# A change to a kernel

A Trainium2 kernel in raw Bass. Each change is traced through the code before it is run; then its result is given, and at the end why.

## The inputs

From the reference program:

~~~python
kernel_name = 'mk_hybrid_d2_jaxref_r8_54d479'
~~~

The reference program's inputs, by name, type and shape:

~~~text
L0_attn_a_x: float32 [4, 1024, 128]
L0_attn_a_qkv_w: float32 [128, 384]
L0_attn_a_qkv_b: float32 [384]
L0_attn_a_proj_w: float32 [128, 128]
L0_attn_a_proj_b: float32 [128]
L0_attn_b_W_A: float32 [128, 128]
L0_attn_b_W_B: float32 [128, 128]
L0_attn_b_W_C: float32 [128, 128]
L0_ffn_Wr: float32 [128, 32]
L0_ffn_br: float32 [32]
L0_ffn_Wg_s: float32 [128, 64]
L0_ffn_bg_s: float32 [64]
L0_ffn_Wu_s: float32 [128, 64]
L0_ffn_bu_s: float32 [64]
L0_ffn_Wd_s: float32 [64, 128]
L0_ffn_bd_s: float32 [128]
L0_ffn_Wg: float32 [32, 128, 64]
L0_ffn_bg: float32 [32, 64]
L0_ffn_Wu: float32 [32, 128, 64]
L0_ffn_bu: float32 [32, 64]
L0_ffn_Wd: float32 [32, 64, 128]
L0_ffn_bd: float32 [32, 128]
L1_attn_a_norm_scale: float32 [128]
L1_attn_a_in_w: float32 [128, 512]
L1_attn_a_in_b: float32 [512]
L1_attn_a_conv_w: float32 [4, 256]
L1_attn_a_conv_b: float32 [256]
L1_attn_a_xproj_w: float32 [256, 96]
L1_attn_a_dt_w: float32 [64, 256]
L1_attn_a_dt_b: float32 [256]
L1_attn_a_A_log: float32 [256, 16]
L1_attn_a_D: float32 [256]
L1_attn_a_out_w: float32 [256, 128]
L1_attn_a_out_b: float32 [128]
L1_attn_b_Wq: float32 [128, 64]
L1_attn_b_Wk: float32 [128, 64]
L1_attn_b_Wv: float32 [128, 128]
L1_attn_b_Wo: float32 [128, 128]
L1_attn_b_Wi: float32 [128, 8]
L1_attn_b_bi: float32 [8]
L1_attn_b_Wf: float32 [128, 8]
L1_attn_b_bf: float32 [8]
L1_attn_b_outnorm_w: float32 [8, 16]
L1_attn_b_Wdown: float32 [128, 128]
L1_ffn_gate_w: float32 [8, 128]
L1_ffn_w1: float32 [8, 128, 128]
L1_ffn_w2: float32 [8, 128, 128]
L1_ffn_w3: float32 [8, 128, 128]
L1_ffn_w1s: float32 [1, 128, 128]
L1_ffn_w2s: float32 [1, 128, 128]
L1_ffn_w3s: float32 [1, 128, 128]
~~~

## The kernel

This version passes the check below. Parts that the changes do not touch are left out, as marked.

~~~python
import concourse.bass as bass
from concourse import mybir
from contextlib import ExitStack
FP32 = mybir.dt.float32
FP32R = mybir.dt.float32r
BF16 = mybir.dt.bfloat16
ALU = mybir.AluOpType
ACT = mybir.ActivationFunctionType
AX = mybir.AxisListType
P = 128
NB, NT, C = 4, 1024, 128
SPB = NT // P
TILES = NB * SPB
SUP = 4
NSUP = TILES // SUP
W = SUP * P
# ... lines 17 to 22 left out
SSM_N, SSM_R, SSM_K = 16, 64, 4
# ... lines 24 to 31 left out
def build(nc, A, out, order=ORDER):
    ctx = ExitStack()
    with ctx:
        def sem(name):
            return ctx.enter_context(nc.semaphore(name))
        def sb(name, shape, dt=FP32, where=ctx):
            return where.enter_context(nc.sbuf_tensor(name, shape, dt))
        X = sb("X", [P, TILES, C])
        ident = sb("ident", [P, P])
        identb = sb("identb", [P, P], BF16)
        settle_cell = sb("settle_cell", [P, 1])
        ln_stats = sb("ln_stats", [P, SUP, 6])
        ln_mv = sb("ln_mv", [P, SUP, 2])
# ... lines 45 to 50 stand in the diff
        sel1 = sb("sel1", [3 * E1, E1, P], BF16)
        gate1_w = sb("gate1_w", [P, E1])
        sel0 = sb("sel0", [3 * E0, PAIRS, P], BF16)
# ... lines 54 to 61 left out
        lin_qkv_b = sb("lin_qkv_b", [P, 3 * C])
        lin_proj_w = sb("lin_proj_w", [P, C])
        lin_proj_b = sb("lin_proj_b", [P, C])
# ... lines 65 to 71 stand in the diff
        ssm_A_log = sb("ssm_A_log", [P, 2, SSM_N])
        ssm_norm = sb("ssm_norm", [P, 1])
        ssm_in_b = sb("ssm_in_b", [P, 4])
        ssm_conv_w = sb("ssm_conv_w", [P, 2, SSM_K])
        ssm_conv_b = sb("ssm_conv_b", [P, 2])
        ssm_dt_b = sb("ssm_dt_b", [P, 2])
        ssm_D = sb("ssm_D", [P, 2])
# ... lines 79 to 97 left out
        for blk in range(2):
# ... lines 99 to 133 left out
        rnn = {n: sb("rnn_" + n, shape, FP32, inner) for n, shape in (
            ("u", [P, 3]), ("v", [P, 3]), ("raw", [P, 3]), ("sq", [P, 3]), ("norm", [P, 3]), ("norm1", [P, 3]), ("inv", [P, 3]),
            ("isig", [P, 3]), ("ones", [P, P]), ("wT", [P, 3, P]), ("CT", [P, P]), ("xT", [P, 2, W]), ("U", [P, NB, SPB, P]),
            ("carry", [P, NB, P + 1]), ("L", [P, 10, P]), ("R", [P, 13, P]), ("G", [P, SPB, P]))}
        inner.close()
        region.close()
# ... lines 140 to 151 stand in the diff
            ("brows", [2, P], FP32), ("bcols", [P, 2], FP32), ("if_pad", [P, 2, 32], FP32), ("qk_pad", [P, 2, 2, P], FP32),
            ("ones", [P, P], BF16), ("indf", [P, MH], FP32), ("ind", [P, MH], BF16), ("head", [P, MH], FP32), ("heads", [P, 2, P], FP32), ("blocks", [P, 4], FP32),
            ("causal", [P, P], BF16), ("later", [P, 2], FP32), ("restart", [P, NT], FP32),
            ("xT", [P, NB * NT], FP32), ("gate", [P, NB * NT], FP32),
            ("i", [P, NT], FP32), ("f", [P, NT], FP32), ("e", [P, NT], FP32), ("u", [P, NT], FP32), ("l", [P, NT], FP32),
            ("m", [P, NT], FP32),
            ("part", [P, NT], BF16), ("a3", [P, NT], BF16), ("b3", [P, NT], BF16), ("mprev", [P, CHUNKS], FP32),
# ... lines 159 to 184 left out
        ln_rstd_done = sem("ln_rstd_done")
        xn_ready = sem("xn_ready")
        xn_turned = sem("xn_turned")
# ... lines 188 to 202 left out
        p_turned, p_wT, p_vec, p_raw, p_sq, p_sum, p_norm, p_sigma, p_scaled = (
            sem("p_" + n) for n in (
# ... lines 205 to 208 left out
                "norm",
                "sigma",
                "scaled"))
        r_bx, r_u, r_step, r_stepped, r_pow, r_power, r_jump, r_carried, r_out, r_add = (
            sem("r_" + n) for n in (
                "bx", "u",
                "step", "stepped",
# ... lines 216 to 226 stand in the diff
             "soft",
             "delta", "du",
             "bb", "bc",
             "bs",
             "da",
             "dbu",
# ... lines 233 to 239 stand in the diff
         g_c, g_oT, g_oTused, g_o, g_um, g_t, g_T, g_state, g_post, g_sq, g_pow, g_y, g_down, g_add) = (sem("g_" + n) for n in (
             "const",
             "ind",
             "pconst",
             "bias",
# ... lines 245 to 288 left out
        def setup_pool(e):
# ... lines 290 to 308 left out
            e.sem_inc(consts_ready, 1)
        def setup_scalar(e):
            e.wait_ge(st_loaded, 16 * 12)
            for k in range(3):
                nc.scalar.activation(f0_hi[:, k, :, :], st0[:, k, :, :], ACT.Copy).then_inc(hi_split, 1)
                kk = I0 if k == 2 else P
                nn = P if k == 2 else I0
                nc.scalar.activation(f0s_hi[0:kk, k, 0:nn], st0s[0:kk, k, 0:nn], ACT.Copy).then_inc(hi_split, 1)
            for k in range(3):
                nc.scalar.activation(f1_hi[:, k, :, :], st1[:, k, :, :], ACT.Copy).then_inc(hi_split, 1)
            e.wait_ge(loaded, 16 * n_loads[0])
            nc.scalar.activation(bd_parts[:, 0, :], bd_raw[:, :], ACT.Copy).then_inc(bd_step, 1)
        def setup_vector(e):
            for k in range(3):
                e.wait_ge(hi_split, 2 * k + 1)
                nc.vector.tensor_tensor(f0_lo[:, k, :, :], st0[:, k, :, :], f0_hi[:, k, :, :].bitcast(FP32),
                                        ALU.subtract).then_inc(lo_split, 1)
# ... lines 326 to 328 left out
                nc.vector.tensor_tensor(f0s_lo[0:kk, k, 0:nn], st0s[0:kk, k, 0:nn], f0s_hi[0:kk, k, 0:nn].bitcast(FP32),
                                        ALU.subtract).then_inc(lo_split, 1)
            for k in range(3):
                e.wait_ge(hi_split, 7 + k)
                nc.vector.tensor_tensor(f1_lo[:, k, :, :], st1[:, k, :, :], f1_hi[:, k, :, :].bitcast(FP32),
                                        ALU.subtract).then_inc(lo_split, 1)
            e.wait_ge(bd_step, 1)
            nc.vector.tensor_tensor(bd_rest[:, :], bd_raw[:, :], bd_parts[:, 0, :], ALU.subtract).then_inc(bd_step, 1)
# ... lines 337 to 339 left out
            nc.vector.tensor_tensor(bd_parts[:, 2, :], bd_rest[:, :], bd_parts[:, 1, :], ALU.subtract).then_inc(bd_step, 1)
# ... lines 341 to 356 left out
        def load_more(e):
            load(e, lin_qkv_w[:, :], A["L0_attn_a_qkv_w"])
            load(e, lin_qkv_b[:, :], row(A["L0_attn_a_qkv_b"]).to_broadcast([P, 3 * C]))
            load(e, lin_proj_w[:, :], A["L0_attn_a_proj_w"])
            load(e, lin_proj_b[:, :], row(A["L0_attn_a_proj_b"]).to_broadcast([P, C]))
            for k, n in enumerate("ABC"):
                load(e, rnn_w[:, k, :], A["L0_attn_b_W_" + n])
            a = "L1_attn_a_"
# ... lines 365 to 371 stand in the diff
            load(e, ssm_out_b[:, :], row(A[a + "out_b"]).to_broadcast([P, C]))
            a2 = "L1_attn_b_"
            for k, n in enumerate(("Wq", "Wk")):
# ... lines 375 to 378 left out
            for k, n in enumerate("if"):
                load(e, ml_if_w[:, k, :], A[a2 + "W" + n])
                load(e, ml_if_b[k:k + 1, :], row(A[a2 + "b" + n]))
            load(e, ml_norm_w[:, :], A[a2 + "outnorm_w"].rearrange("(a h) d -> a (h d)", a=1).to_broadcast([P, C]))
            load(e, ml_down_w[:, :], A[a2 + "Wdown"])
            load(e, ssm_A_log[:, :, :], A[a + "A_log"].rearrange("(k p) n -> p k n", p=P))
        def more_consts(step):
# ... lines 386 to 392 stand in the diff
            e.wait_ge(ln_stats_done, n + 1)
            settle(e)
            for k in range(SUP):
# ... lines 396 to 401 stand in the diff
            nc.gpsimd.tensor_tensor(ln_rstd[:, :], ln_var[:, :], minus_half[:, 0:SUP], ALU.pow).then_inc(ln_rstd_done, 1)
        def ln_vector_norm(e, n, i):
            e.wait_ge(ln_rstd_done, n + 1)
            e.wait_ge(xn_turned, n)
            for k in range(SUP):
                last = nc.vector.tensor_scalar(xn[:, k, :], X[:, bass.ds(i * SUP + k, 1), :], ln_mv[:, k, 0:1],
                                               ln_rstd[:, k:k + 1], ALU.subtract, ALU.mult)
            last.then_inc(xn_ready, 1)
        def ln_tensor(e, n, bank):
            e.wait_ge(xn_ready, n + 1)
            for k in range(SUP):
                last = nc.tensor.transpose(bank[:, k * P:(k + 1) * P], xn[:, k, :], ident[:, :])
            last.then_inc(xn_turned, 1)
# ... lines 415 to 454 left out
        GB, UB, WB, YB, MISC = banks[0:2], banks[2:4], banks[4:6], banks[6], banks[7]
# ... lines 456 to 519 left out
        def mlp_vector(e, m, ln0):
            D = mlp
            def prep(par, j, st):
# ... lines 523 to 527 left out
                elif st == 2:
# ... lines 529 to 533 left out
                    nc.vector.tensor_tensor(D["xl"][:, par, :], D["xT"][:, :], D["xh"][:, par, :].bitcast(FP32),
                                            ALU.subtract).then_inc(m_xs, 1)
                elif st in (4, 5):
# ... lines 537 to 541 left out
                    def split(w, rest, w3, E):
# ... lines 543 to 596 left out
                    nc.vector.tensor_tensor(D["gs"][:, b, :], GB[b][:, :], D["wb"][:, b, :], ALU.mult).then_inc(m_gs, 1)
            def front(par, j, q, mm, rr):
# ... lines 599 to 604 left out
                if m.kind == 0:
                    ins = nc.vector.scalar_tensor_tensor(dst, UB[b][0:K, :], bu_sb[0:K, q:q + 1], D["sil"][0:K, b, :],
                                                         ALU.add, ALU.mult)
                else:
                    ins = nc.vector.tensor_tensor(dst, UB[b][:, :], D["sil"][:, b, :], ALU.mult)
# ... lines 610 to 619 left out
            def finish(j, st):
                if st:
                    e.wait_ge(m_yt, j + (m.sup0 + 1))
                    at = bass.ds(j * SUP, SUP)
                    nc.vector.tensor_tensor(X[:, at, :], X[:, at, :], MISC[:, :].rearrange("p (k c) -> p k c", k=SUP),
                                            ALU.add).then_inc(m_xadd, 1)
# ... lines 626 to 631 left out
        def mlp_scalar(e, m, ln0):
            D = mlp
            def prep(par, j, st):
# ... lines 635 to 640 left out
                elif st == 3:
# ... lines 642 to 645 left out
                    if m.kind == 0:
                        nc.scalar.activation(D["aff"][0:E0, :], MISC[0:E0, :], ACT.Sigmoid,
                                             bias=router0_b[:, :]).then_inc(m_aff, 1)
# ... lines 649 to 670 left out
            def front(par, j, q, mm, rr):
                b, K, routed = (par * m.slots + q) % 2, m.width(q), q < m.routed
                if m.kind == 0:
                    e.wait_ge(m_gate, mm + 1)
                    ins = nc.scalar.activation(D["sil"][0:K, b, :], GB[b][0:K, :], ACT.Silu, bias=bg_sb[0:K, q:q + 1])
                elif routed:
                    e.wait_ge(m_gs, rr + (1 - m.spared))
                    ins = nc.scalar.activation(D["sil"][:, b, :], D["gs"][:, b, :], ACT.Silu)
                else:
                    e.wait_ge(m_gate, mm + 1)
                    ins = nc.scalar.activation(D["sil"][:, b, :], GB[b][:, :], ACT.Silu)
# ... lines 682 to 686 left out
            def finish(j, st):
                if st == 0:
                    e.wait_ge(m_down, (j + 1) * m.slots + (m.slot0 + CREDIT))
                    e.wait_ge(m_yt, j + m.sup0)
                    nc.scalar.activation(D["yT"][:, :], YB[:, :], ACT.Copy).then_inc(m_yT, 1)
# ... lines 692 to 704 left out
        def mlp_tensor(e, m, ln0):
            D = mlp
            E = E0 if m.kind == 0 else E1
# ... lines 708 to 771 left out
            def finish(j, st):
                if st:
                    e.wait_ge(m_yT, j + (m.sup0 + 1))
                    ready = 3 if m.kind == 1 and st == 1 else 2
                    e.wait_ge(m_wT, min(j + ready, NSUP) + m.sup0 if isinstance(j, int) else j + (m.sup0 + ready))
                    e.wait_ge(m_xadd, j + m.sup0)
                    for k in range(SUP):
                        last = nc.tensor.transpose(MISC[:, k * P:(k + 1) * P], D["yT"][:, k * P:(k + 1) * P], ident[:, :])
                    last.then_inc(m_yt, 1)
# ... lines 781 to 926 left out
                        lambda: nc.vector.tensor_scalar(D["norm1"][:, :], D["norm"][:, :], 1e-12, None, ALU.add),
# ... lines 928 to 947 left out
        def spectral_scalar(e, stage):
# ... lines 949 to 951 left out
            def half(n):
# ... lines 953 to 955 left out
                nc.scalar.activation(D["norm"][:, :], PW[1][:, 0:3], ACT.Sqrt).then_inc(p_norm, 1)
# ... lines 957 to 979 left out
        def rnn_vector(e, ln0):
# ... lines 981 to 990 left out
            for s in range(1, SPB):
                e.wait_ge(r_step, s)
                nc.vector.tensor_tensor(U[:, :, s, :], U[:, :, s, :], banks[3][:, :].rearrange("p (b j) -> p b j", b=NB),
                                        ALU.add).then_inc(r_stepped, 1)
            e.wait_ge(r_stepped, SPB - 1)
            nc.vector.tensor_copy(D["carry"][:, :, 1:P + 1], U[:, :, SPB - 1, :]).then_inc(r_carried, 1)
            for n in range(7):
# ... lines 998 to 1001 left out
                nc.vector.tensor_tensor(D["carry"][:, :, 1 + d:P + 1], D["carry"][:, :, 1 + d:P + 1],
                                        banks[3 + n % 2][:, 0:NB * (P - d)].rearrange("p (b j) -> p b j", b=NB),
                                        ALU.add).then_inc(r_carried, 1)
            for i in range(NSUP):
                e.wait_ge(r_out, i + 1)
                at = slice(i * SUP, (i + 1) * SUP)
                nc.vector.tensor_tensor(X[:, at, :], X[:, at, :], banks[5 + i % 2][:, :].rearrange("p (k c) -> p k c", k=SUP),
                                        ALU.add).then_inc(r_add, 1)
# ... lines 1010 to 1014 left out
        def rnn_scalar(e, ln0):
            D = rnn
            def stage(s, i, b, par):
                if s == 1:
                    e.wait_ge(xn_turned, i + (ln0 + 1))
                    e.wait_ge(r_bx, i - 1 if not isinstance(i, int) else max(i - 1, 0))
                    nc.scalar.activation(D["xT"][:, par, :], banks[0][:, :], ACT.Copy).then_inc(xT_ready, 1)
                elif s == 2:
                    e.wait_ge(r_bx, i + 1)
                    nc.scalar.activation(D["U"][:, :, :, :].rearrange("p b s j -> p (b s j)")[:, bass.ds(i * W, W)], banks[1 + par][:, :], ACT.Copy).then_inc(r_u, 1)
            spectral_scalar(e, stage)
            for n, (kind, k, _, _) in enumerate(RECIPES):
                e.wait_ge(r_pow, n + 1)
                dst = {"L": lambda: D["L"][:, LI[k], :], "R": lambda: D["R"][:, RI[k], :], "G": lambda: D["G"][:, k, :]}[kind]()
                nc.scalar.activation(dst, POWER_BANKS[n % 4][:, 0:P], ACT.Copy).then_inc(r_power, 1)
# ... lines 1030 to 1087 left out
                        nc.tensor.matmul(dst, U[:, b, s, :], D["CT"][:, :], start=True, stop=False)
                        last = nc.tensor.matmul(dst, carry[:, b, 0:P], D["G"][:, s + 1, :], start=False, stop=True)
                last.then_inc(r_out, 1)
# ... lines 1091 to 1103 stand in the diff
            def prepare(half, b, at, what):
                prep(what, b, half, at + PRODUCTS.get(what, 0))
            for piece in HALF0:
# ... lines 1107 to 1110 left out
            def body(b, is_first, last):
                for q in range(2 * SSM_N):
                    for ahead, piece in ((2, far), (1, front)) if lane == 2 else ((1, front), (2, far)):
                        if not (last and q + ahead >= 2 * SSM_N):
# ... lines 1115 to 1121 stand in the diff
                            prepare(1, b, b * 22 + 12, piece[0])
                    if not last:
                        for piece in HALF0:
                            if piece[lane] + SSM_N == q:
# ... lines 1126 to 1138 stand in the diff
        def ssm_vector(e, ln0):
            D = ssm
            def prep(what, b, half, at):
# ... lines 1142 to 1179 stand in the diff
                                                   ALU.subtract, ALU.subtract).then_inc(s_delta, 1)
# ... lines 1181 to 1222 stand in the diff
                    e.wait_ge(s_out, b * 2 + k + 1)
                    at = bass.ds(b * SPB + k * SUP, SUP)
# ... lines 1225 to 1233 stand in the diff
            ssm_order(e.Fori, 1, prep, nothing, nothing, back, finish, result)
        def evac_number(b, half, k):
            return 2 + k if started(b, half) else (b * 22 + (12 + k) if half else (b - 1) * 22 + (24 + k))
        def ssm_pool(e, ln0):
# ... lines 1238 to 1248 stand in the diff
                    nc.gpsimd.tensor_tensor(X[:, at, :], X[:, at, :], ssm_out_b[:, None, :].to_broadcast([P, SPB, C]),
                                            ALU.add).then_inc(s_pb, 1)
            def front(b, half, n):
                c = b * 2 + half
# ... lines 1253 to 1266 stand in the diff
            D = ssm
# ... lines 1268 to 1274 stand in the diff
                    nc.scalar.activation(D["xT"][:, :].rearrange("p (j s) -> p s j", s=SPB)[:, u * SUP:(u + 1) * SUP, :],
                                         PROD[u][:, :].rearrange("p (s j) -> p s j", s=SUP), ACT.Copy,
                                         scale=ssm_norm[:, :]).then_inc(s_evac, 1)
                elif what[0] == "h":
                    k = int(what[1])
                    if k == 0 and half == 1:
                        e.wait_ge(s_evac, at - 9)
                        nc.scalar.activation(D["hp"][:, 1, :, 0:SSM_K - 1], D["hp"][:, 0, :, W:W + SSM_K - 1], ACT.Copy)
                    ready(at)
                    nc.scalar.activation(D["hp"][:, half, k, SSM_K - 1:], PROD[k][:, :], ACT.Identity,
                                         bias=ssm_in_b[:, k:k + 1]).then_inc(s_evac, 1)
                elif what[0] == "g":
# ... lines 1287 to 1293 stand in the diff
                    ready(at)
                    nc.scalar.activation(D["cv"][:, half, k, :], PROD[k][:, :], ACT.Identity, bias=ssm_conv_b[:, k:k + 1]).then_inc(s_evac, 1)
                elif what == "silu":
                    e.wait_ge(s_evac, evac_number(b, half, 5) + 1)
                    nc.scalar.activation(D["cv"][:, half, :, :], D["cv"][:, half, :, :], ACT.Silu).then_inc(s_silu, 1)
                    nc.scalar.activation(D["gs"][:, half, :, :], D["gs"][:, half, :, :], ACT.Silu).then_inc(s_silu, 1)
                elif what == "ts":
                    ready(at)
# ... lines 1302 to 1309 stand in the diff
                    e.wait_ge(s_delta, c * 3)
                    nc.scalar.activation(D["zb"][:, k, :], PROD[k][:, :], ACT.Identity, bias=ssm_dt_b[:, k:k + 1]).then_inc(s_evac, 1)
                elif what == "soft":
                    e.wait_ge(s_evac, evac_number(b, half, 9) + 1)
                    for step, (dst, src, fn, scale, bias) in enumerate((
                            ("ez", "zb", ACT.Abs, 1.0, 0.0), ("ez", "ez", ACT.Exp, -1.0, 0.0),
                            ("uz", "ez", ACT.Identity, 1.0, 1.0), ("lz", "uz", ACT.Ln, 1.0, 0.0))):
                        for k in range(2):
                            if step:
                                e.wait_ge(s_soft, c * 8 + (2 * step - 1 + k))
                            nc.scalar.activation(D[dst][:, k, :], D[src][:, k, :], fn, scale=scale, bias=bias).then_inc(s_soft, 1)
# ... lines 1321 to 1327 stand in the diff
                if n == 0:
                    e.wait_ge(s_delta, c * 3 + 3)
                for blk in range(2):
                    u = c * UNITS + (2 * n + blk)
                    e.wait_ge(s_scan, u + (1 + RING - DA_RING))
                    nc.scalar.activation(DABANK[blk][:, :], D["delta"][:, half, blk, :], ACT.Exp,
                                         scale=D["negA"][:, blk, n:n + 1]).then_inc(s_da, 1)
            nc.scalar.preload_act_table(ACT.Ln)
            nc.scalar.activation(D["negA"][:, :, :], ssm_A_log[:, :, :], ACT.Exp).then_inc(s_const, 1)
            e.wait_ge(s_const, 7)
            ssm_order(e.Fori, 3, prep, far, front, nothing, nothing, nothing)
            e.sem_inc(xT_ready, NSUP)
        def ssm_tensor(e, ln0):
            D = ssm
            def free(b, half, k):
# ... lines 1343 to 1348 stand in the diff
                if k is None:
                    return
                if k < 0:
                    u = int(what[-1])
                    if not started(b, half):
                        e.wait_ge(s_evac, (b - 1) * 22 + (22 + u) - 1)
                    ln_tensor_to(e, b * 2 + u + ln0, PROD[u])
                    return
                free(b, half, k)
                xT = D["xT"][:, half * W:(half + 1) * W]
                if what[0] in "hg":
                    blk = int(what[1])
                    at_w = blk + (2 if what[0] == "g" else 0)
                    if what == "h0":
                        e.wait_ge(s_evac, evac_number(b, half, 0))
                    last = nc.tensor.matmul(PROD[blk][:, :], ssm_in_w[:, at_w * P:(at_w + 1) * P], xT, start=True, stop=True)
                elif what[0] == "c":
                    blk = int(what[1])
                    e.wait_ge(s_evac, evac_number(b, half, 1) + 1)
                    for tap in range(SSM_K):
                        last = nc.tensor.matmul(PROD[blk][:, :], D["diag"][:, blk, tap, :], D["hp"][:, half, blk, tap:tap + W],
                                                start=(tap == 0), stop=(tap == SSM_K - 1))
                elif what == "ts":
                    e.wait_ge(s_silu, c * 2 + 1)
                    for blk in range(2):
                        last = nc.tensor.matmul(PROD[0][0:SSM_R, :], ssm_xproj[:, blk, 0:SSM_R], D["cv"][:, half, blk, :],
# ... lines 1375 to 1381 stand in the diff
                    e.wait_ge(s_evac, evac_number(b, half, 6) + 1)
                    last = nc.tensor.matmul(PROD[blk][:, :], ssm_dt_w[:, blk * P:(blk + 1) * P], D["ts"][:, :], start=True, stop=True)
                last.then_inc(s_prod, 1)
            def ln_tensor_to(e, n, bank):
                e.wait_ge(xn_ready, n + 1)
                for k in range(SUP):
                    last = nc.tensor.transpose(bank[:, k * P:(k + 1) * P], xn[:, k, :], ident[:, :])
                last.then_inc(xn_turned, 1)
                e.sem_inc(s_prod, 1)
# ... lines 1391 to 1414 stand in the diff
                        s = k * SUP + t
                        for blk in range(2):
                            ins = nc.tensor.matmul(PROD[k][:, t * C:(t + 1) * C],
                                                   D["yb"][:, blk, :].rearrange("p (j s) -> p s j", s=SPB)[:, s, :],
                                                   ssm_out_w[:, blk, :], start=(blk == 0), stop=(blk == 1))
                    ins.then_inc(s_out, 1)
            e.wait_ge(s_const, 7)
# ... lines 1422 to 1453 left out
        def ml_vector(e, ln0):
# ... lines 1455 to 1468 left out
            nc.vector.tensor_copy(
                D["brows"][:, :].rearrange("p (b r h) -> p b r h", b=NB, h=MH)[:, :, 0:3, :],
                ml_if_b[:, None, None, :].to_broadcast([2, NB, 3, MH])).then_inc(g_const, 1)
# ... lines 1472 to 1476 left out
            nc.vector.reduce_sum(D["blocks"][:, :], ident[:, :].rearrange("p (h d) -> p h d", d=32), AX.X).then_inc(g_const, 1)
# ... lines 1478 to 1480 left out
            nc.vector.tensor_copy(D["heads"][:, :, :].rearrange("p g (h d) -> p (g h) d", d=32),
                                  D["head"][:, :, None].to_broadcast([P, MH, 32])).then_inc(g_ind, 1)
# ... lines 1483 to 1499 left out
            V.scalar_tensor_tensor(r["e"], r["u"], 1.0, r["e"], ALU.subtract, ALU.subtract).then_inc(g_rows, 1)
            e.wait_ge(g_rows, 11)
            V.scalar_tensor_tensor(r["l"], r["f"], 0.0, r["l"], ALU.min, ALU.subtract).then_inc(g_rows, 1)
            e.wait_ge(g_rows, 12)
            V.tensor_tensor(r["l"], r["l"], r["e"], ALU.add).then_inc(g_rows, 1)
            e.wait_ge(g_rows, 13)
            V.tensor_tensor_scan(r["L"], D["restart"][:, :], r["l"], 0.0, ALU.mult, ALU.add).then_inc(g_rows, 1)
            e.wait_ge(g_rows, 14)
            V.tensor_tensor_scan(r["m"], r["l"], r["i"], FAR, ALU.add, ALU.max).then_inc(g_rows, 1)
# ... lines 1509 to 1511 left out
            V.tensor_tensor(r["b"], r["L"], r["m"], ALU.subtract).then_inc(g_rows, 1)
            e.wait_ge(g_rows, 16)
            V.tensor_tensor(chunks(r["i"]), chunks(r["a"]), chunks(r["b"])[:, :, P - 1:P].to_broadcast([P, CHUNKS, P]), ALU.add)
            V.tensor_tensor(chunks(r["f"]), chunks(r["b"]), D["mprev"][:, :, None].to_broadcast([P, CHUNKS, P]),
                            ALU.add).then_inc(g_rows, 1)
            e.wait_ge(g_rows, 20)
            at = 20
            for x, parts in (("a", "a3"), ("b", "b3")):
                for k in range(2):
# ... lines 1521 to 1523 left out
                    V.scalar_tensor_tensor(r[parts] if k else r[x], r["part"], D["later"][:, k:k + 1], r[x], ALU.mult,
                                           ALU.add).then_inc(g_rows, 1)
# ... lines 1526 to 1537 left out
            def pre(c, par, k):
                if k == 0:
# ... lines 1540 to 1543 left out
                    V.tensor_copy(D["xc"][:, par, :].rearrange("p (b t) -> p b t", b=NB),
                                  D["xT"][:, :].rearrange("p (b t) -> p b t", b=NB)[:, :, bass.ds(c * P, P)]).then_inc(g_xc, 1)
# ... lines 1546 to 1578 left out
            def post(c, par, piece):
# ... lines 1580 to 1582 left out
                def steps(at, *todo):
# ... lines 1584 to 1667 left out
        def ml_scalar(e, ln0):
# ... lines 1669 to 1682 left out
            for k, name in ((1, "f"), (0, "i")):
                for half in range(2):
                    n += 1
                    e.wait_ge(g_gate, n)
                    nc.scalar.activation(D[name][:, half * W:(half + 1) * W], banks[n - 1][:, :], ACT.Tanh, scale=1.0 / GATE_CAP,
                                         bias=D["bcols"][:, k:k + 1]).then_inc(g_rows, 1)
# ... lines 1689 to 1870 left out
        def _(e):
# ... lines 1872 to 1874 left out
            for b in range(NB):
                e.dma_start(out[b].rearrange("(j s) c -> j s c", s=SPB), X[:, b * SPB:(b + 1) * SPB, :]).then_inc(stored, 16)
            e.wait_ge(stored, 16 * NB)
        @block.vector
        def _(e):
            for s in (m_upused, m_h, g_c, g_T):
                e.sem_inc(s, CREDIT)
            e.sem_inc(g_state, NB)
            e.sem_inc(s_scan, RING)
            run(e, "vector")
        @block.scalar
        def _(e):
            for s in (m_silu, m_wbs):
                e.sem_inc(s, CREDIT)
            e.sem_inc(s_da, RING)
            run(e, "scalar")
# ... lines 1891 to 1897 stand in the diff
            e.sem_inc(m_down, CREDIT)
            e.sem_inc(g_o, CREDIT)
            e.sem_inc(s_acc, RING)
# ... lines 1901 to 1917 left out
~~~

## The check

Each version is built for the chip and then run in the instruction-level simulator with its race detector on. The run must end, and the outputs must be finite and agree with the reference within bounds. A version can fail by a data race, a semaphore race, a deadlock, NaN or inf, wrong values, a read of memory that it has not written, or a refusal by the build. The simulator fills memory that was never written with NaN and refuses most reads of bytes that still belong to an earlier tile.

## Change 1, to the kernel above

~~~diff
--- before.py
+++ after.py
@@ -45,6 +45,8 @@
         ln_var = sb("ln_var", [P, SUP])
         ln_rstd = sb("ln_rstd", [P, SUP])
         minus_half = sb("minus_half", [P, P])
+        ln_nm = sb("ln_nm", [P, SUP])
+        ln_nb = sb("ln_nb", [P, SUP])
         xn = sb("xn", [P, SUP, C])
         f1_hi = sb("f1_hi", [P, 3, SLOTS1, P], FP32R)
         f1_lo = sb("f1_lo", [P, 3, SLOTS1, P], FP32R)
@@ -65,7 +67,7 @@
         rnn_w = sb("rnn_w", [P, 3, P])
         ssm_in_w = sb("ssm_in_w", [P, 4 * P])
         ssm_xproj = sb("ssm_xproj", [P, 2, SSM_R])
-        ssm_xbc = sb("ssm_xbc", [P, 2, 96])
+        ssm_xbc = sb("ssm_xbc", [P, 2, 64])
         ssm_dt_w = sb("ssm_dt_w", [SSM_R, 2 * P])
         ssm_out_w = sb("ssm_out_w", [P, 2, C])
         ssm_out_b = sb("ssm_out_b", [P, C])
@@ -140,12 +142,12 @@
         region = ExitStack()
         ssm = {n: sb("ssm_" + n, shape, dt, region) for n, shape, dt in (
             ("ms", [P, SUP], FP32), ("ms2", [P, SUP], FP32), ("xT", [P, NT], FP32), ("hp", [P, 2, 2, W + SSM_K - 1], FP32),
-            ("gs", [P, 2, 2, W], FP32), ("cv", [P, 2, 2, W], FP32), ("ts", [SSM_R, W], FP32), ("v0", [96, W], FP32),
-            ("r", [96, W], FP32), ("bc", [96, 2, W], BF16), ("zb", [P, 2, W], FP32), ("ez", [P, 2, W], FP32), ("uz", [P, 2, W], FP32), ("lz", [P, 2, W], FP32),
+            ("gs", [P, 2, 2, W], FP32), ("cv", [P, 2, 2, W], FP32), ("ts", [SSM_R, W], FP32),
+            ("bc", [64, 2, W], FP32R), ("zb", [P, 2, W], FP32), ("ez", [P, 2, W], FP32), ("uz", [P, 2, W], FP32), ("lz", [P, 2, W], FP32),
             ("delta", [P, 2, 2, W], FP32), ("du", [P, 2, 2, W], FP32), ("negA", [P, 2, SSM_N], FP32),
-            ("last", [P, 2 * SSM_N], FP32), ("bs", [P, 2, W], FP32), ("dbu", [P, 4, W], FP32),
-            ("st", [P, 4, W], FP32), ("sc", [P, 4, W], FP32), ("y2", [P, 2, W], FP32), ("yb", [P, 2, NT], FP32),
-            ("sel1", [96, 32], FP32), ("sel", [96, 32, P], BF16), ("diag", [P, 2, SSM_K, P], FP32))}
+            ("last", [P, SSM_N, 2], FP32), ("bs", [P, 2, W], FP32), ("dbu", [P, 2, 2, W], FP32),
+            ("st", [P, 2, 2, W], FP32), ("sc", [P, 2, 2, W], FP32), ("yb", [P, 2, NT], FP32),
+            ("sel1", [64, 32], FP32), ("sel", [64, 32, P], FP32R), ("diag", [P, 2, SSM_K, P], FP32), ("diagD", [P, 2, P], FP32))}
         region.close()
         region = ExitStack()
         ml = {n: sb("ml_" + n, shape, dt, region) for n, shape, dt in (
@@ -216,11 +218,11 @@
                 "pow", "power",
                 "jump", "carried",
                 "out", "add"))
-        (s_const, s_diag, s_rms, s_rpow, s_prod, s_evac, s_silu, s_split, s_soft, s_delta, s_du, s_bb, s_bc, s_bs, s_da, s_dbu, s_scan,
-         s_mult, s_acc, s_y, s_y3, s_out, s_oadd, s_pb) = (sem("s_" + n) for n in (
+        (s_const, s_diag, s_rms, s_rpow, s_nb, s_prod, s_evac, s_silu, s_split, s_soft, s_delta, s_du, s_bb, s_bc, s_bs, s_da, s_dbu, s_scan,
+         s_mult, s_acc, s_y, s_out, s_oadd, s_pb) = (sem("s_" + n) for n in (
              "const",
              "diag",
-             "rms", "rpow",
+             "rms", "rpow", "nb",
              "prod", "evac",
              "silu",
              "split",
@@ -233,7 +235,7 @@
              "scan",
              "mult",
              "acc",
-             "y", "y3",
+             "y",
              "out", "oadd",
              "pb"))
         (g_const, g_ind, g_pconst, g_bias, g_open, g_opened, g_gate, g_rows, g_turn, g_xc, g_bm, g_b0, g_b0used, g_vk, g_vkused, g_kw, g_e, g_D, g_s,
@@ -365,7 +367,7 @@
             load(e, ssm_in_w[:, :], A[a + "in_w"])
             xw = A[a + "xproj_w"].rearrange("(k p) n -> p k n", p=P)
             load(e, ssm_xproj[:, :, :], xw[:, :, 0:SSM_R])
-            for j in range(3):
+            for j in range(2):
                 load(e, ssm_xbc[:, :, 32 * j:32 * (j + 1)], xw[:, :, SSM_R:SSM_R + 32])
             load(e, ssm_dt_w[:, :], A[a + "dt_w"])
             load(e, ssm_out_w[:, :, :], A[a + "out_w"].rearrange("(k p) n -> p k n", p=P))
@@ -386,7 +388,7 @@
             pass
         def settle(e):
             nc.vector.memset(settle_cell[:, :], 0.0)
-        def ln_vector_stats(e, n, i):
+        def ln_vector_stats(e, n, i, negate=False):
             for k in range(SUP):
                 last = nc.vector.bn_stats(ln_stats[:, k, :], X[:, bass.ds(i * SUP + k, 1), :])
             last.then_inc(ln_stats_done, 1)
@@ -396,6 +398,8 @@
                 last = nc.vector.bn_aggr(ln_mv[:, k, :], ln_stats[:, k, :])
             last.then_inc(ln_mv_done, 1)
             e.wait_ge(ln_mv_done, n + 1)
+            if negate:
+                nc.vector.tensor_scalar(ln_nm[:, :], ln_mv[:, :, 0], -1.0, None, ALU.mult)
             nc.vector.tensor_scalar(ln_var[:, :], ln_mv[:, :, 1], LN_EPS, None, ALU.add).then_inc(ln_var_done, 1)
         def ln_pool(e, n):
             e.wait_ge(ln_var_done, n + 1)
@@ -1091,13 +1095,13 @@
         YBANK, BBANK, CBANK, DABANK, PROD = banks[0:2], banks[2], banks[3], banks[4:6], banks[6:8]
         UNITS, RING, DA_RING = 2 * SSM_N, 4, 2
         HALF1 = [("bias", 0, 0, 0), ("h0", 0, 0, 1), ("h1", 0, 0, 1), ("g0", 0, 3, 4), ("g1", 0, 3, 4), ("c0", 0, 5, 6), ("c1", 0, 6, 7),
-                 ("silu", 0, 0, 8), ("ts", 0, 9, 10), ("bc", 0, 10, 11), ("split", 12, 0, 0), ("dt0", 0, 11, 12),
-                 ("dt1", 0, 12, 13), ("soft", 0, 0, 13), ("delta", 14, 0, 0)]
-        HALF0 = [("stats0", -6, 0, 0), ("rms0", -5, 0, 0), ("norm0", -4, -3, -2), ("stats1", -3, 0, 0), ("rms1", -2, 0, 0),
-                 ("norm1", -1, 0, 1), ("h0", 0, 2, 3), ("h1", 0, 2, 3), ("g0", 0, 4, 5), ("g1", 0, 4, 5), ("c0", 0, 6, 7),
-                 ("c1", 0, 7, 8), ("silu", 0, 0, 9), ("ts", 0, 10, 11), ("bc", 0, 11, 12), ("split", 13, 0, 0),
-                 ("dt0", 0, 12, 13), ("dt1", 0, 13, 13), ("soft", 0, 0, 13), ("delta", 14, 0, 0)]
-        RESULT_AT = 2
+                 ("silu", 0, 0, 8), ("ts", 0, 9, 10), ("bc", 0, 10, 11), ("split", 11, 0, 0), ("dt0", 0, 11, 12),
+                 ("dt1", 0, 12, 12), ("soft", 0, 0, 12), ("delta", 13, 0, 0)]
+        HALF0 = [("stats0", -8, 0, 0), ("xn0", 0, 0, -6), ("norm0", 0, -5, -4), ("stats1", -5, 0, 0), ("xn1", 0, 0, -3),
+                 ("norm1", 0, -2, -1), ("h0", 0, 0, 1), ("h1", 0, 0, 1), ("g0", 0, 3, 4), ("g1", 0, 3, 4), ("c0", 0, 5, 6),
+                 ("c1", 0, 6, 7), ("silu", 0, 0, 8), ("ts", 0, 9, 10), ("bc", 0, 10, 11), ("split", 11, 0, 0),
+                 ("dt0", 0, 11, 12), ("dt1", 0, 12, 12), ("soft", 0, 0, 12), ("delta", 13, 0, 0)]
+        RESULT_AT = {1: 3, 2: 2, 3: 2}
         PRODUCTS = {"norm0": -2, "norm1": -1, "h0": 0, "h1": 1, "g0": 2, "g1": 3, "c0": 4, "c1": 5, "ts": 6, "bc": 7,
                     "dt0": 8, "dt1": 9}
         def ssm_order(fori, lane, prep, far, front, back, finish, result):
@@ -1115,7 +1119,7 @@
                             piece(b + (q + ahead) // (2 * SSM_N), (q + ahead) // SSM_N % 2, (q + ahead) % SSM_N)
                     if lane != 2:
                         back(b, q // SSM_N, q % SSM_N)
-                    if q == RESULT_AT and not is_first:
+                    if q == RESULT_AT[lane] and not is_first:
                         result(b - 1, False)
                     for piece in HALF1:
                         if piece[lane] == q:
@@ -1126,13 +1130,11 @@
                                 prepare(0, b + 1, b * 22 + 24, piece[0])
                     if lane == 2:
                         back(b, q // SSM_N, q % SSM_N)
-                    if q == SSM_N - 1:
-                        finish(b, 0)
-                finish(b, 1)
             body(0, True, False)
             with fori(0, NB - 2) as it:
                 body(it + 1, False, False)
             body(NB - 1, False, True)
+            finish(NB - 1, 1)
             result(NB - 1, True)
         def started(b, half):
             return isinstance(b, int) and b == 0 and half == 0
@@ -1142,38 +1144,16 @@
                 c = b * 2 + half
                 if what[:-1] == "stats":
                     i = b * 2 + int(what[-1])
-                    ln_vector_stats(e, i + ln0, i)
-                elif what[:-1] == "rms":
-                    i = b * 2 + int(what[-1])
-                    e.wait_ge(ln_rstd_done, i + (ln0 + 1))
-                    nc.vector.tensor_tensor(D["ms"][:, :], ln_rstd[:, :], ln_rstd[:, :], ALU.mult).then_inc(s_rms, 1)
-                    e.wait_ge(s_rms, i * 4 + 1)
-                    nc.vector.tensor_tensor(D["ms"][:, :], D["ms"][:, :], ln_mv[:, :, 1], ALU.mult).then_inc(s_rms, 1)
-                    e.wait_ge(s_rms, i * 4 + 2)
-                    nc.vector.tensor_scalar(D["ms"][:, :], D["ms"][:, :], 1e-6, None, ALU.add).then_inc(s_rms, 1)
-                elif what[:-1] == "norm":
-                    i = b * 2 + int(what[-1])
-                    e.wait_ge(s_rpow, i + 1)
-                    nc.vector.tensor_tensor(ln_rstd[:, :], ln_rstd[:, :], D["ms2"][:, :], ALU.mult).then_inc(s_rms, 1)
-                    e.wait_ge(s_rms, i * 4 + 4)
-                    ln_vector_norm(e, i + ln0, i)
+                    e.wait_ge(s_nb, i)
+                    ln_vector_stats(e, i + ln0, i, negate=True)
                 elif what == "split":
-                    if not started(b, half):
-                        e.wait_ge(s_bc, (c - 1) * SSM_N)
                     e.wait_ge(s_evac, evac_number(b, half, 7) + 1)
-                    bc, v0, r = D["bc"][:, half, :], D["v0"], D["r"]
-                    steps = (lambda: nc.vector.tensor_copy(bc[0:96], v0[0:96, :]),
-                             lambda: nc.vector.tensor_tensor(r[:, :], v0[:, :], bc[0:96], ALU.subtract),
-                             lambda: [nc.vector.tensor_copy(bc[32 * j:32 * (j + 1)], r[32 * j:32 * (j + 1), :]) for j in (1, 2)][-1],
-                             lambda: nc.vector.tensor_tensor(bc[64:96], r[64:96, :], bc[64:96], ALU.subtract))
-                    for k, ins in enumerate(steps):
-                        if k:
-                            e.wait_ge(s_split, c * 4 + k)
-                        ins().then_inc(s_split, 1)
+                    lo = D["bc"][32:64, half, :]
+                    nc.vector.tensor_tensor(lo, PROD[1][32:64, :], lo.bitcast(FP32), ALU.subtract).then_inc(s_split, 1)
                 elif what == "delta":
                     if not started(b, half):
                         e.wait_ge(s_da, (c - 1) * UNITS + RING)
-                        e.wait_ge(s_dbu, (c - 1) * UNITS + RING)
+                        e.wait_ge(s_dbu, (c - 1) * SSM_N + 2)
                     delta = D["delta"][:, half, :, :]
                     e.wait_ge(s_soft, c * 8 + 6)
                     nc.vector.scalar_tensor_tensor(D["ez"][:, :, :], D["uz"][:, :, :], 1.0, D["ez"][:, :, :],
@@ -1181,42 +1161,34 @@
                     e.wait_ge(s_soft, c * 8 + 8)
                     nc.vector.scalar_tensor_tensor(delta, D["zb"][:, :, :], 0.0, D["lz"][:, :, :], ALU.max,
                                                    ALU.add).then_inc(s_delta, 1)
-                    e.wait_ge(s_delta, c * 3 + 2)
-                    nc.vector.tensor_tensor(delta, delta, D["ez"][:, :, :], ALU.subtract).then_inc(s_delta, 1)
-                    e.wait_ge(s_delta, c * 3 + 3)
-                    nc.vector.tensor_tensor(D["du"][:, half, :, :], D["delta"][:, half, :, :], D["cv"][:, half, :, :],
-                                            ALU.mult).then_inc(s_du, 1)
             def back(b, half, n):
-                c = b * 2 + half
+                c, k = b * 2 + half, n % 2
+                e.wait_ge(s_dbu, c * SSM_N + (n + 3))
                 for blk in range(2):
                     u = c * UNITS + (2 * n + blk)
-                    ring = (2 * n + blk) % RING
                     e.wait_ge(s_da, u + (RING + 1))
-                    e.wait_ge(s_dbu, u + (RING + 1))
-                    last = D["last"][:, 2 * n + blk:2 * n + blk + 1]
-                    nc.vector.tensor_tensor_scan(D["st"][:, ring, :], DABANK[blk][:, :], D["dbu"][:, ring, :],
-                                                 last if half else 0.0, ALU.mult, ALU.add).then_inc(s_scan, 1)
-                for blk in range(2):
-                    u = c * UNITS + (2 * n + blk)
-                    ring = (2 * n + blk) % RING
-                    e.wait_ge(s_scan, u + (RING + 1))
-                    if half == 0:
-                        nc.vector.tensor_copy(D["last"][:, 2 * n + blk:2 * n + blk + 1], D["st"][:, ring, W - 1:W])
-                    if blk == 0:
-                        e.wait_ge(s_bc, c * SSM_N + (n + 1))
-                    e.wait_ge(s_acc, u + 1)
-                    nc.vector.tensor_tensor(D["sc"][:, ring, :], D["st"][:, ring, :], CBANK[:, :], ALU.mult).then_inc(s_mult, 1)
+                    nc.vector.tensor_tensor_scan(D["st"][:, k, blk, :], DABANK[blk][:, :], D["dbu"][:, k, blk, :],
+                                                 D["last"][:, n, blk:blk + 1] if half else 0.0, ALU.mult,
+                                                 ALU.add).then_inc(s_scan, 1)
+                if n == 0 and half:
+                    finish(b, 0)
+                elif n == 0 and not started(b, half):
+                    finish(b - 1, 1)
+                e.wait_ge(s_scan, c * UNITS + (2 * n + 2 + RING))
+                if half == 0:
+                    nc.vector.tensor_copy(D["last"][:, n, :], D["st"][:, k, :, W - 1])
+                e.wait_ge(s_bc, c * SSM_N + (n + 1))
+                e.wait_ge(s_acc, c * UNITS + (2 * n + 2))
+                nc.vector.tensor_tensor(D["sc"][:, k, :, :], D["st"][:, k, :, :], CBANK[:, None, :].to_broadcast([P, 2, W]),
+                                        ALU.mult).then_inc(s_mult, 1)
             def finish(b, half):
                 c = b * 2 + half
                 e.wait_ge(s_acc, (c + 1) * UNITS + RING)
                 if not first(b):
                     e.wait_ge(s_out, b * 2)
                 for blk in range(2):
-                    nc.vector.scalar_tensor_tensor(D["y2"][:, blk, :], D["cv"][:, half, blk, :], ssm_D[:, blk:blk + 1],
-                                                   YBANK[blk][:, :], ALU.mult, ALU.add).then_inc(s_y, 1)
-                e.wait_ge(s_y, c * 2 + 2)
-                nc.vector.tensor_tensor(D["yb"][:, :, half * W:(half + 1) * W], D["y2"][:, :, :], D["gs"][:, half, :, :],
-                                        ALU.mult).then_inc(s_y3, 1)
+                    nc.vector.tensor_tensor(D["yb"][:, blk, half * W:(half + 1) * W], YBANK[blk][:, :], D["gs"][:, half, blk, :],
+                                            ALU.mult).then_inc(s_y, 1)
             def result(b, last):
                 e.wait_ge(s_pb, b + 1)
                 for k in range(2):
@@ -1225,9 +1197,9 @@
                     nc.vector.tensor_tensor(X[:, at, :], X[:, at, :], PROD[k][:, :].rearrange("p (k c) -> p k c", k=SUP),
                                             ALU.add).then_inc(s_oadd, 1)
             nc.vector.memset(D["hp"][:, 0, :, 0:SSM_K - 1], 0.0)
-            nc.vector.reduce_sum(D["sel1"][:, :], ident[0:96, 0:96].rearrange("p (j m) -> p m j", j=3), AX.X).then_inc(s_diag, 1)
+            nc.vector.reduce_sum(D["sel1"][:, :], ident[0:64, 0:64].rearrange("p (j m) -> p m j", j=2), AX.X).then_inc(s_diag, 1)
             e.wait_ge(s_diag, 1)
-            nc.vector.tensor_copy(D["sel"][:, :, :], D["sel1"][:, :, None].to_broadcast([96, 32, P])).then_inc(s_const, 1)
+            nc.vector.tensor_copy(D["sel"][:, :, :], D["sel1"][:, :, None].to_broadcast([64, 32, P])).then_inc(s_const, 1)
             e.wait_ge(s_const, 6)
             nc.vector.tensor_scalar(D["negA"][:, :, :], D["negA"][:, :, :], -1.0, None, ALU.mult).then_inc(s_const, 1)
             e.wait_ge(s_const, 7)
@@ -1238,11 +1210,29 @@
             D = ssm
             def prep(what, b, half, at):
                 i = b * 2 + int(what[-1]) if what[-1] in "01" else None
+                c = b * 2 + half
                 if what[:-1] == "stats":
+                    e.wait_ge(xn_ready, i + ln0)
                     ln_pool(e, i + ln0)
-                elif what[:-1] == "rms":
+                    ms, ms2 = D["ms"][:, :], D["ms2"][:, :]
+                    e.wait_ge(ln_rstd_done, i + (ln0 + 1))
+                    nc.gpsimd.tensor_tensor(ms, ln_rstd[:, :], ln_rstd[:, :], ALU.mult).then_inc(s_rms, 1)
+                    e.wait_ge(s_rms, i * 4 + 1)
+                    nc.gpsimd.tensor_tensor(ms, ms, ln_mv[:, :, 1], ALU.mult).then_inc(s_rms, 1)
+                    e.wait_ge(s_rms, i * 4 + 2)
+                    nc.gpsimd.tensor_scalar(ms, ms, 1e-6, None, ALU.add).then_inc(s_rms, 1)
                     e.wait_ge(s_rms, i * 4 + 3)
-                    nc.gpsimd.tensor_tensor(D["ms2"][:, :], D["ms"][:, :], minus_half[:, 0:SUP], ALU.pow).then_inc(s_rpow, 1)
+                    nc.gpsimd.tensor_tensor(ms2, ms, minus_half[:, 0:SUP], ALU.pow).then_inc(s_rpow, 1)
+                    e.wait_ge(s_rpow, i + 1)
+                    nc.gpsimd.tensor_tensor(ln_rstd[:, :], ln_rstd[:, :], ms2, ALU.mult).then_inc(s_rms, 1)
+                    e.wait_ge(s_rms, i * 4 + 4)
+                    nc.gpsimd.tensor_tensor(ln_nb[:, :], ln_nm[:, :], ln_rstd[:, :], ALU.mult).then_inc(s_nb, 1)
+                elif what == "delta":
+                    delta = D["delta"][:, half, :, :]
+                    e.wait_ge(s_delta, c * 3 + 2)
+                    nc.gpsimd.tensor_tensor(delta, delta, D["ez"][:, :, :], ALU.subtract).then_inc(s_delta, 1)
+                    e.wait_ge(s_delta, c * 3 + 3)
+                    nc.gpsimd.tensor_tensor(D["du"][:, half, :, :], delta, D["cv"][:, half, :, :], ALU.mult).then_inc(s_du, 1)
                 elif what == "bias":
                     e.wait_ge(xn_ready, b * 2 + (ln0 + 2))
                     at = bass.ds(b * SPB, SPB)
@@ -1253,14 +1243,13 @@
                 if n == 0:
                     e.wait_ge(s_du, c + 1)
                 e.wait_ge(s_bs, c * SSM_N + (n + 1))
-                for blk in range(2):
-                    u = c * UNITS + (2 * n + blk)
-                    e.wait_ge(s_scan, u + 1)
-                    nc.gpsimd.tensor_tensor(D["dbu"][:, (2 * n + blk) % RING, :], D["du"][:, half, blk, :], D["bs"][:, n % 2, :],
-                                            ALU.mult).then_inc(s_dbu, 1)
+                e.wait_ge(s_scan, c * UNITS + (2 * n + 2))
+                nc.gpsimd.tensor_tensor(D["dbu"][:, n % 2, :, :], D["du"][:, half, :, :],
+                                        D["bs"][:, n % 2, None, :].to_broadcast([P, 2, W]), ALU.mult).then_inc(s_dbu, 1)
             for blk in range(2):
                 for k in range(SSM_K):
-                    last = nc.gpsimd.tensor_scalar(D["diag"][:, blk, k, :], ident[:, :], ssm_conv_w[:, blk, k:k + 1], None, ALU.mult)
+                    nc.gpsimd.tensor_scalar(D["diag"][:, blk, k, :], ident[:, :], ssm_conv_w[:, blk, k:k + 1], None, ALU.mult)
+                last = nc.gpsimd.tensor_scalar(D["diagD"][:, blk, :], ident[:, :], ssm_D[:, blk:blk + 1], None, ALU.mult)
             last.then_inc(s_const, 4)
             ssm_order(e.Fori, 1, prep, nothing, front, nothing, nothing, nothing)
         def ssm_scalar(e, ln0):
@@ -1268,7 +1257,15 @@
             ready = lambda at: e.wait_ge(s_prod, at + 1)
             def prep(what, b, half, at):
                 c = b * 2 + half
-                if what[:-1] == "norm":
+                if what[:-1] == "xn":
+                    i = b * 2 + int(what[-1])
+                    e.wait_ge(s_nb, i + 1)
+                    e.wait_ge(xn_turned, i + ln0)
+                    for k in range(SUP):
+                        last = nc.scalar.activation(xn[:, k, :], X[:, bass.ds(i * SUP + k, 1), :], ACT.Identity,
+                                                    bias=ln_nb[:, k:k + 1], scale=ln_rstd[:, k:k + 1])
+                    last.then_inc(xn_ready, 1)
+                elif what[:-1] == "norm":
                     u = int(what[-1])
                     i = b * 2 + u
                     e.wait_ge(xn_turned, i + (ln0 + 1))
@@ -1287,7 +1284,7 @@
                     k = int(what[1])
                     ready(at)
                     if not started(b, half):
-                        e.wait_ge(s_y3, c - 1)
+                        e.wait_ge(s_y, (c - 1) * 2)
                     nc.scalar.activation(D["gs"][:, half, k, :], PROD[k][:, :], ACT.Identity, bias=ssm_in_b[:, 2 + k:3 + k]).then_inc(s_evac, 1)
                 elif what[0] == "c":
                     k = int(what[1])
@@ -1302,8 +1299,9 @@
                     nc.scalar.activation(D["ts"][:, :], PROD[0][0:SSM_R, :], ACT.Copy).then_inc(s_evac, 1)
                 elif what == "bc":
                     ready(at)
-                    e.wait_ge(s_split, c * 4)
-                    nc.scalar.activation(D["v0"][:, :], PROD[1][0:96, :], ACT.Copy).then_inc(s_evac, 1)
+                    if not started(b, half):
+                        e.wait_ge(s_bc, (c - 1) * SSM_N)
+                    nc.scalar.activation(D["bc"][:, half, :], PROD[1][0:64, :], ACT.Copy).then_inc(s_evac, 1)
                 elif what[:2] == "dt":
                     k = int(what[2])
                     ready(at)
@@ -1321,7 +1319,7 @@
             def far(b, half, n):
                 c = b * 2 + half
                 e.wait_ge(s_bb, c * SSM_N + (n + 1))
-                e.wait_ge(s_dbu, c * UNITS + (2 * n + RING - 2))
+                e.wait_ge(s_dbu, c * SSM_N + (n + 1))
                 nc.scalar.activation(D["bs"][:, n % 2, :], BBANK[:, :], ACT.Copy).then_inc(s_bs, 1)
             def front(b, half, n):
                 c = b * 2 + half
@@ -1343,6 +1341,8 @@
                 e.wait_ge(s_evac, evac_number(b, half, k) - 1)
                 if half == 1 and k in (2, 3) and not first(b):
                     e.wait_ge(s_oadd, b * 2)
+                if k == 9:
+                    e.wait_ge(s_split, b * 2 + half + 1)
             def prep(what, b, half, at):
                 c = b * 2 + half
                 k = PRODUCTS.get(what)
@@ -1375,7 +1375,7 @@
                                                 start=(blk == 0), stop=(blk == 1))
                 elif what == "bc":
                     for blk in range(2):
-                        last = nc.tensor.matmul(PROD[1][0:96, :], ssm_xbc[:, blk, :], D["cv"][:, half, blk, :],
+                        last = nc.tensor.matmul(PROD[1][0:64, :], ssm_xbc[:, blk, :], D["cv"][:, half, blk, :],
                                                 start=(blk == 0), stop=(blk == 1))
                 else:
                     blk = int(what[2])
@@ -1391,24 +1391,26 @@
             def far(b, half, n):
                 c = b * 2 + half
                 if n == 0:
-                    e.wait_ge(s_split, c * 4 + 4)
+                    e.wait_ge(s_split, c + 1)
                 e.wait_ge(s_bs, c * SSM_N + n)
                 nc.tensor.matmul(BBANK[:, :], D["sel"][:, n, :], D["bc"][:, half, :], start=True, stop=True).then_inc(s_bb, 1)
             def front(b, half, n):
                 c = b * 2 + half
-                e.wait_ge(s_mult, c * UNITS + 2 * n)
+                e.wait_ge(s_mult, c * SSM_N + n)
                 nc.tensor.matmul(CBANK[:, :], D["sel"][:, SSM_N + n, :], D["bc"][:, half, :], start=True, stop=True).then_inc(s_bc, 1)
             def back(b, half, n):
                 c = b * 2 + half
                 if n == 0:
                     e.wait_ge(s_y, c * 2)
+                if n == 0:
+                    for blk in range(2):
+                        nc.tensor.matmul(YBANK[blk][:, :], D["diagD"][:, blk, :], D["cv"][:, half, blk, :], start=True, stop=False)
+                e.wait_ge(s_mult, c * SSM_N + (n + 1))
                 for blk in range(2):
-                    u = c * UNITS + (2 * n + blk)
-                    e.wait_ge(s_mult, u + 1)
-                    nc.tensor.matmul(YBANK[blk][:, :], ident[:, :], D["sc"][:, (2 * n + blk) % RING, :], start=(n == 0),
+                    nc.tensor.matmul(YBANK[blk][:, :], ident[:, :], D["sc"][:, n % 2, blk, :], start=False,
                                      stop=(n == SSM_N - 1)).then_inc(s_acc, 1)
             def result(b, last):
-                e.wait_ge(s_y3, b * 2 + 2)
+                e.wait_ge(s_y, b * 4 + 4)
                 e.wait_ge(s_evac, b * 22 + (22 if last else 36))
                 for k in range(2):
                     for t in range(SUP):
@@ -1891,7 +1893,7 @@
         @block.gpsimd
         def _(e):
             e.sem_inc(m_hl, CREDIT)
-            e.sem_inc(s_dbu, RING)
+            e.sem_inc(s_dbu, 2)
             run(e, "gpsimd")
         @block.tensor
         def _(e):
~~~

### Trace

1. Hunks in order.
- New SBUF `ln_nm`, `ln_nb`; `ssm_xbc` 96 to 64 columns.
- SSM region: `v0`, `r`, `y2` dropped; `bc`, `sel` become FP32R on 64 partitions; `dbu`, `st`, `sc` become [P, 2, 2, W]; `last` becomes [P, 16, 2]; `diagD` added.
- Semaphores: `s_nb` added, `s_y3` dropped. Two loads of B/C columns instead of three. `ln_vector_stats` gains `negate`.
- Schedule tables `HALF1`, `HALF0`, `RESULT_AT` changed; `finish` moved into vector `back`.
- Vector: rms chain and norm gone, split is one instruction, `back` is merged over blk.
- Pool: rms chain, `ln_nb`, delta tail, merged `dbu`, `diagD`.
- Scalar: new `xn` piece, `bc` evacuation straight into `D["bc"]`.
- Tensor: `s_split` wait for k = 9, 64-row products, `diagD` product into YBANK, new counts. `s_dbu` seed RING to 2.

2. LayerNorm handoff. Is `ln_nm` complete when Pool reads it? Vector writes it just before the `ln_var` instruction whose completion increments `ln_var_done`. Pool waits for that in `ln_pool`, and the Trainium skill (PSUM page) says the Vector queue is strict FIFO. Reuse is held by vector's `e.wait_ge(s_nb, i)`: for i = 1 the value 1 means the previous `ln_nb` product is done. Pool overwrites `ln_rstd` only after `xn_ready >= i + ln0`, when scalar has read the previous pair. Within Pool every dependent step has its own `s_rms`, `s_rpow` or `ln_rstd_done` wait. With bias `-mean*rstd` and scale `rstd`, ACTIVATE gives `(x-mean)*rstd`. Closed.

3. Split. Scalar writes `bc[0:64]` rounded, and vector overwrites rows 32:64 with PSUM minus rounded, after `s_evac >= evac_number(...,7)+1`. Only one tensor input is in PSUM, and both inputs start at partition 32. The next user of PROD[1] is dt1, and `if k == 9: e.wait_ge(s_split, b * 2 + half + 1)` holds it. B/C consumers wait `s_split >= c + 1`. Reuse of `bc[half]` waits `s_bc >= (c-1)*16`, the end of chunk c-2. Closed.

4. Rings. `s_dbu` starts at 2. For c = 0, n = 0, vector waits for 3, the first Pool product. Pool waits `s_scan >= 2`, below the seed 4; at n = 2 it waits for 6, both scans of n = 0. Scalar's `bs` rewrite at n = 2 waits `s_dbu >= 3`, the product of n = 0. `sc` reuse at n = 2 waits `s_acc >= 6`, that is seed 4 plus the two accumulations of n = 0. CBANK rewrite for n waits `s_mult >= n`. Closed.

5. Delta and Y. Pool's subtract waits `s_delta >= c*3+2` and gives c*3+3; scalar's next `zb` write waits for that third count. `diagD` is covered by the constant increment of 4 on the last Pool constant. Does `diagD` read `cv` safely? Gates for c wait `s_y >= (c-1)*2`, meaning finish of c-2, which follows the last Y accumulation. The diagD product opens YBANK with start=True after `s_y >= c*2`, and later ones use start=False. Closed.

6. Order of products. Lane numbers: vector and Pool 1, tensor 2, scalar 3. `HALF1` pieces run at `piece[lane] == q` with base b*22+12; `HALF0` pieces run at `piece[lane] + SSM_N == q` with base b*22+24. Tensor, b = 0:
- q = 11: `("dt0", 0, 11, 12)`, number 20, bringing `s_prod` to 21.
- q = 11: `("norm0", 0, -5, -4)`, since -5+16 = 11, number 24-2 = 22.
- q = 12: `("dt1", 0, 12, 12)`, number 12+9 = 21.
So tensor issues number 22 before number 21. Before the change norm0 was at -3, q = 13, after dt1 at 12.

7. Does any wait put dt1 ahead again? norm0 for b = 1 waits `s_evac >= (b - 1) * 22 + (22 + u) - 1` = 21. Evacuation of half 1 k = 8 (dt0) is number 20, so its completion gives 21. This wait can be met without dt1. `ln_tensor_to` also waits `xn_ready`, produced by scalar's xn0 at q = 16-6 = 10, before q = 12 on that queue. norm0 therefore runs and `e.sem_inc(s_prod, 1)` takes `s_prod` to 22, while dt1's matmul is still behind it in program order.

8. Could scalar be held otherwise? At q = 12 scalar runs dt0 (`ready(20)`, `s_prod >= 21`), then dt1 with `ready(21)`, `s_prod >= 22`. Its other wait is `s_delta >= c*3`, from the previous chunk. The value 22 comes from the norm0 transposes into PROD[0]. Scalar then executes `activation(D["zb"][:, 1, :], PROD[1][:, :], ...)`. Tensor writes PROD[1] for dt1 only at q = 12, after norm0 and the q = 12 far and front pieces. Its `free` wait is `s_evac >= 20`, and `s_split` is older. Nothing orders that matmul with the scalar read, in either direction. Both touch PSUM bank 7, all quadrants.

9. Deadlock instead? Scalar's wait is satisfied early, and norm0's wait needs only dt0. Scalar's norm0 evacuation waits `xn_turned`, already raised. No cycle appears before the conflict. Without the detector, `zb` for block 1 would take the old B/C contents of PROD[1], so dt would be wrong as well.

10. Remaining schedule. norm1 is at q = 14 on tensor and 15 on scalar, after dt1. The opening `HALF0` pass shows no such inversion in its list order. Scalar order at q = 12 is dt0, dt1, soft, then norm0, so evacuation numbers stay in order and only tensor is inverted. `result` on tensor at q = 2 waits `s_evac >= b*22+36`, met by h1 at scalar q = 1; vector's result at q = 3 comes after finish in back at q = 0. Closed.

11. Weighing. No illegal operand was found. The numbered-product inversion occurs in every body except the last, first at b = 0, q = 11 to 12. The scalar read of PROD[1] and the dt1 matmul are unordered on every schedule. The forecast is a data race on that PSUM bank, with wrong `zb` values as its consequence.

Verdict before the run: it fails with a data race (chance of passing: 4 in 100).

### Result

The version deadlocked.

~~~text
DeadlockException: Deadlock detected!
simulate(): machine quiescent with 5 timeline(s) still parked — deadlock:
  Core 0: PE waits for ACT, ACT waits for PE.
  The program has branches, so an instruction said to be still to come may never run.
  Core 0: PE is stuck at I-16123 (EventSemaphore, just before kernel.py:1388): s_evac (Sem159) is 20 and must be >= 21. ACT I-8514 (Activation, kernel.py:1309) would add 1, but comes 3 instructions after I-8510, where ACT is stuck; 45 more instructions would add to it.
  Core 0: ACT is stuck at I-8510 (EventSemaphore, just before kernel.py:1323): s_bb (Sem165) is 14 and must be >= 15. PE I-16133 (Matmult, kernel.py:1396) would add 1, but comes 8 instructions after I-16123, where PE is stuck; 81 more instructions would add to it.
  Core 0: DVE is stuck at I-3101 (EventSemaphore, just before kernel.py:1182): s_bc (Sem166) is 13 and must be >= 14. PE I-16135 (Matmult, kernel.py:1400) would add 1, but comes 9 instructions after I-16123, where PE is stuck; 82 more instructions would add to it.
  Core 0: SP is stuck at I-114 (DMACopy, kernel.py:1878): phase_done (Sem110) is 20 and must be >= 36. PL I-12400 (Drain, just before kernel.py:406) would add 1, but comes 246 instructions after I-11885, where PL is stuck; 15 more instructions would add to it.
  Core 0: PL is stuck at I-11885 (EventSemaphore, just before kernel.py:1247): s_bs (Sem167) is 14 and must be >= 15. ACT I-8511 (Activation, kernel.py:1323) would add 1, but comes 1 instruction after I-8510, where ACT is stuck; 81 more instructions would add to it.
~~~

## Trying a fix

In body 0, PE is stuck in norm0 for batch 1: `s_evac` is 20 and must be 21, namely (1-1)*22+22-1. ACT raises that count by evacuating dt0 at q = 12. Before its q = 12 pieces, ACT runs `far` for n = 14, which needs `s_bb` >= 15 and finds 14. PE issues that B product at its own q = 12, after norm0, which the change moved from -3 to -5, hence q = 11. That closes the cycle; `s_bc` 13 and `s_bs` 14 hold DVE and Pool behind it. The same entry also issues product 22 before dt1's 21, which would let ACT read PROD[1] early. A repair can place norm0 after dt1 on PE. Relaxing the wait would endanger dt0 in PROD[0]; the schedule entry mends both faults.

~~~diff
--- before.py
+++ after.py
@@ -1098,5 +1098,5 @@
                  ("silu", 0, 0, 8), ("ts", 0, 9, 10), ("bc", 0, 10, 11), ("split", 11, 0, 0), ("dt0", 0, 11, 12),
                  ("dt1", 0, 12, 12), ("soft", 0, 0, 12), ("delta", 13, 0, 0)]
-        HALF0 = [("stats0", -8, 0, 0), ("xn0", 0, 0, -6), ("norm0", 0, -5, -4), ("stats1", -5, 0, 0), ("xn1", 0, 0, -3),
+        HALF0 = [("stats0", -8, 0, 0), ("xn0", 0, 0, -6), ("norm0", 0, -3, -3), ("stats1", -5, 0, 0), ("xn1", 0, 0, -3),
                  ("norm1", 0, -2, -1), ("h0", 0, 0, 1), ("h1", 0, 0, 1), ("g0", 0, 3, 4), ("g1", 0, 3, 4), ("c0", 0, 5, 6),
                  ("c1", 0, 6, 7), ("silu", 0, 0, 8), ("ts", 0, 9, 10), ("bc", 0, 10, 11), ("split", 11, 0, 0),
~~~

PE now issues dt0 at q = 11, dt1 at 12, norm0 at 13 and norm1 at 14, so the products stay numbered 20 to 23. ACT's `far` for n = 14 and dt0 evacuation precede norm0's need. At q = 13 ACT evacuates norm0 before xn1, and PE's q = 13 far and front need only earlier ACT work. No count or space changes. The risk left is a fault in the later, unreached iterations or a numerical bound. Chance of passing: 85 in 100.

The patched version failed with a semaphore race.

~~~text
SemaphoreRace: PE (I-16146) increments semaphore 158:s_prod from 22 to 23 and is not ordered after Activation (I-8516)'s wait for it >= 22, which can be met by PE (I-16132) (incremented it to 22) and also by this update: on hardware the wait may pass after either.
~~~

### A second try, on top of the first

The first fault is gone and another it hid now shows. ACT's wait for `s_prod` >= 22 belongs to dt1, product 21; PE I-16132 raises the count to 22 as that matmul completes. I-16146, raising it to 23, is most likely norm0's `e.sem_inc(s_prod, 1)`, which hangs on no matmul. Its `s_evac` wait asks for 21, dt0's evacuation, so it follows neither dt1's completion nor ACT's wait. The change moved ACT's dt1 from q = 13, behind a `far` wait on a B product issued after dt1, to q = 12, before it. The repair must order norm0's increment after that wait. Waiting for 22 evacuations does so, keeping the new dt1 slot; norm1 already asks for 22. Norm evacuations wait on `xn_turned`, so they have no such `s_prod` wait.

~~~diff
--- before.py
+++ after.py
@@ -1352,5 +1352,5 @@
                     u = int(what[-1])
                     if not started(b, half):
-                        e.wait_ge(s_evac, (b - 1) * 22 + (22 + u) - 1)
+                        e.wait_ge(s_evac, (b - 1) * 22 + 22)
                     ln_tensor_to(e, b * 2 + u + ln0, PROD[u])
                     return
~~~

The twenty-second evacuation is dt1's, on ACT behind the racing wait, so PE's later increment is ordered after it. ACT reaches dt1 at q = 12, needing only PE's q = 12 products, while norm0 stands at 13 on both engines; no cycle forms. For later batches the count grows by 22 on both sides. The new risk is small: another race or a bound in parts of the schedule no run has reached. Chance of passing: 84 in 100.

The patched version passed the check.

The run confirms both edits together: the build, the race detector and the values pass; the patched version was not run on a chip. The patch cures both faults. It gives up the earlier norm0 slots on tensor and scalar, and norm0's transposes can no longer overlap dt1's evacuation; scalar's -3 was not tested alone. "needing only PE's q = 12 products" and "need only earlier ACT work" are false: ACT also waits for `s_scan` and `s_dbu`, and PE's front for `s_mult`. "The repair must order norm0's increment after that wait" is too strict: ordering it after the completion of dt1's product would also do.

## Why change 1 failed

A wait holds every later instruction of its stream. The PSUM page of the Trainium skill adds that matmuls keep program order and ScalarE is strict FIFO, so a chip would hang too. Before the change, tensor's norm0 at q = 13 stood behind far(14). For the second fault, on a semaphore whose every increment is 1, as `s_prod`, an increment that a `>=` wait did not count must follow that wait or the increments it counted, unless the waiting engine already knows those complete; in the old order ACT's far(15) wait stood ahead of its dt1 wait and could pass only after a B product that tensor issues after dt1, so dt1's product was already complete.

The trace in hindsight. Steps 7 to 9 went wrong. Step 6 had found the misplaced norm0, but step 7 said "norm0 therefore runs" once its wait was seen to need only dt0. It never asked whether ACT can reach dt0 while PE stands at q = 11. Step 8 named `s_delta` as the other wait and left out `e.wait_ge(s_bb, c * SSM_N + (n + 1))`, which stands ahead of both dt pieces. Step 9's "No cycle appears" is therefore false, and step 11 carries the omission into a race "on every schedule".

The race on PROD[1] cannot be reached in this order, since norm0 never gets past its wait. In the patched version dt1 precedes norm0 on tensor, but issue order alone was not enough, as the run after the first try showed: `e.sem_inc(s_prod, 1)` also had to follow scalar's dt1 wait or the increment by dt1's own product.

To carry over. When a piece moves earlier in one engine's schedule, find the step at which the other engine issues the increment it waits for, and list every wait ahead of that instruction, checking that none needs work queued behind the moved piece. Then check that the piece's own increments cannot meet a wait meant for an earlier one.
